# A change to a kernel

A Trainium2 kernel in raw Bass. Each change is traced through the code before it is run; then its result is given, and at the end why.

## The inputs

The reference program's inputs, by name, type and shape:

~~~text
x: float32 [2048, 256]
adj: float32 [2048, 2048]
L0_gnn_W1: float32 [256, 256]
L0_gnn_b1: float32 [256]
L0_gnn_W3: float32 [256, 256]
L0_gnn_b3: float32 [256]
L0_gnn_Wf: float32 [256, 256]
L0_gnn_bf: float32 [256]
L0_ffn_gate_w: float32 [256, 8]
L0_ffn_W1: float32 [8, 256, 1024]
L0_ffn_W2: float32 [8, 1024, 256]
L0_ffn_W3: float32 [8, 256, 1024]
~~~

## The kernel

This version passes the check below. Parts that the changes do not touch are left out, as marked.

~~~python
import concourse.bass as bass
from concourse import mybir
from concourse.alu_op_type import AluOpType as ALU
from contextlib import ExitStack
F32 = mybir.dt.float32
F32R = mybir.dt.float32r
BF16 = mybir.dt.bfloat16
I32 = mybir.dt.int32
U32 = mybir.dt.uint32
ACT = mybir.ActivationFunctionType
AX = mybir.AxisListType
def gnn_and_routed_ffn(nc, x, adj, W1, b1, W3, b3, Wf, bf, gate_w, EW1, EW2, EW3, out):
    P = nc.NUM_PARTITIONS
    N, D = x.shape
    E, _, H = EW1.shape
    KD = D // P
    KH = H // P
    NT = N // P
    CT = 4
    NC = NT // CT
    CW = CT * P
    TOPK = 2
    TILES = (TOPK * N + E * (P - 1)) // P
    EPS = 1e-5
    HW = 512
    RING = 3
    YR = 3
    assert TILES % YR == 0 and NT * E == P and KD == 2
    table = nc.dram_tensor("ffn_in_rows", (N + P, D), F32).ap()
    ctx = ExitStack()
    with ctx:
        def sem(name):
            return ctx.enter_context(nc.semaphore(name))
        KB = 1024
        arena = ctx.enter_context(nc.sbuf_tensor("arena", [P, 202 * KB // 4], F32))
        base = 16512
        def at(name, shape, dtype, kb):
            return nc.alloc_sbuf_tensor_at(name, shape, dtype, offset=base + int(kb * KB))
        adj_s = at("adj_s", [P, NT, N], F32, 0)
        x_in = at("x_in", [P, NT, D], F32, 112)
        Z = at("Z", [P, 2, NT, D], F32R, 128)
        z2 = at("z2", [P, NT, D], F32, 160)
# ... lines 43 to 57 left out
        EWS = 12 * H
# ... lines 59 to 66 left out
        def sb(name, shape, dt):
            return ctx.enter_context(nc.sbuf_tensor(name, shape, dt))
# ... lines 69 to 82 left out
        def cut(*shape):
            n = 1
            for s in shape:
                n *= s
            v = route[:, used[0]:used[0] + n]
            used[0] += n
            if len(shape) == 1:
                return v
            names = " ".join("abcd"[:len(shape)])
            return v.rearrange(f"p ({names}) -> p {names}", **dict(zip("abcd", shape)))
        stats = sb("stats", [P, CT, 6], F32)
        mv = sb("mv", [P, CT, 2], F32)
        std = sb("std", [P, CT], F32)
        rstd = sb("rstd", [P, CT], F32)
        m8 = cut(CT, E)
        ix8 = cut(CT, E).bitcast(U32)
# ... lines 99 to 129 left out
        bank = [ctx.enter_context(nc.psum_tensor(f"bank{i}", [P, HW], F32)) for i in range(8)]
# ... lines 131 to 140 left out
        def token_bank(c, i):
            return (sm + acc[c % 2])[i]
        def oh_slot(c, n):
            m = 2 * CT * c + n
            four = c >= NC - 2
            used = m - 1 if not four or (c == NC - 2 and n < 2) else m - 3
            q, mask, s3 = (oh_q, oh_m, oh_s) if not four or n % 4 < 2 else (oh_q2, oh_m2, oh_s2)
            return q[:, n % 2, :], mask[:, n % 2, :], s3[:, n % 2, :], used
# ... lines 149 to 153 left out
        s_zero = sem("s_zero")
        s_x = [sem(f"s_x_in{g}") for g in range(NC)]
        s_w1 = sem("s_W1_in")
        s_w = sem("s_weights_in")
# ... lines 158 to 162 left out
        s_var = sem("s_var")
        s_xn = sem("s_xn")
        s_xtp = sem("s_xT_psum")
        s_xt = sem("s_xT")
# ... lines 167 to 218 left out
        SLOTS = [NT + (10 if c == NC - 2 else 2) for c in range(NC)]
        HOT = [[NT + k for k in ((10, 10, 11, 11, 12, 12, 13, 13) if c == NC - 2 else (3, 4, 6, 7, 9, 10, 12, 13))]
               for c in range(NC)]
        STEPS = HOT[-1][-1] + 2
        S1 = NC * NT
        block = ctx.enter_context(nc.Block())
        def static(v):
            return isinstance(v, int)
        def expert_load(sp, e, n):
            w = (EW1, EW3, EW2)[n]
            k = (KD, KD, KH)[n]
            one = w[bass.ds(e, 1), :, :].rearrange("o (k p) d -> p (o k) d", k=k)
            sp.dma_start(w_raw[:, n, :].rearrange("p (k d) -> p k d", k=k), one).then_inc(s_raw[n], 16)
        def ew_part(buf, n, lo):
            o = buf * EWS
            if n == 2:
                return ew[:, o + 8 * H + 2 * H * lo:o + 8 * H + 2 * H * (lo + 1)]
            v = ew[:, o + 4 * H * lo:o + 4 * H * (lo + 1)].rearrange("p (k d) -> p k d", k=KD)
            return v[:, :, n * H:(n + 1) * H]
        def raw_part(n):
            raw = w_raw[:, n, :]
            return raw if n == 2 else raw.rearrange("p (k d) -> p k d", k=KD)
        def plan_of(engine, j):
            v = engine.value_load(te_i[0:1, bass.ds(j, 1)], min_val=0, max_val=12 * E * E - 1)
            return v % E, v // E % E, v // (E * E) % 4, v // (4 * E * E)
        def refill(engine, plan, n, third):
            e, _, _, fill = plan
            for buf in range(2):
                with engine.If(fill == buf + 1):
                    third(e + 1, buf, n)
        @block.sync
        def _(sp):
            xv = x.rearrange("(t p) d -> p t d", p=P)
            adj_rows = adj.rearrange("(t p) n -> t p n", p=P)
            def x_load(g):
                sp.dma_start(x_in[:, CT * g:CT * (g + 1), :], xv[:, CT * g:CT * (g + 1), :]).then_inc(s_x[g], 16)
            def weight_load(i, w, done):
                sp.dma_start(Wg[:, i, :, :], w.rearrange("(k p) d -> p k d", p=P)).then_inc(done, 16)
# ... lines 257 to 275 left out
            def residual(c):
                sp.dma_start(x_res[:, :, :], xv[:, CT * c:CT * (c + 1), :]).then_inc(s_xres, 16)
# ... lines 278 to 302 left out
        def _(pool):
            own = [0]
            def settle(ins):
                own[0] += 1
                ins.then_inc(s_pool, 1)
                pool.wait_ge(s_pool, own[0])
            settle(nc.gpsimd.memset(ident[:, :], 0.0))
            nc.gpsimd.affine_select(out=ident[:, :], in_=ident[:, :], compare_op=ALU.not_equal, fill=1.0, base=0,
                                    pattern=[[-1, P]], channel_multiplier=1).then_inc(s_const, 1)
            nc.gpsimd.memset(zero_rows[:, :], 0.0).then_inc(s_const, 1)
            settle(nc.gpsimd.memset(ones_b[:, :], 1.0))
            settle(nc.gpsimd.affine_select(out=tri[:, :], in_=ones_b[:, :], compare_op=ALU.is_gt, fill=0.0, base=0,
                                           pattern=[[1, P]], channel_multiplier=-1))
            nc.gpsimd.iota(iota[:, :], pattern=[[1, P]], base=0, channel_multiplier=0,
                           allow_small_or_imprecise_dtypes=True)
            nc.gpsimd.iota(pcol[:, :], pattern=[[0, 1]], base=0, channel_multiplier=1,
                           allow_small_or_imprecise_dtypes=True)
            nc.gpsimd.iota(vcol[:, :], pattern=[[-P, NT]], base=N, channel_multiplier=-1,
                           allow_small_or_imprecise_dtypes=True).then_inc(s_const, 1)
            settle(nc.gpsimd.memset(m_run[:, :, :], 0.0))
            settle(nc.gpsimd.memset(eq_q[:, :], 1.0))
            settle(nc.gpsimd.affine_select(out=eq_q[:, :], in_=eq_q[:, :], compare_op=ALU.is_ge, fill=0.0, base=0,
                                           pattern=[[-NT, E]], channel_multiplier=1))
            settle(nc.gpsimd.affine_select(out=eq_q[:, :], in_=eq_q[:, :], compare_op=ALU.is_ge, fill=0.0,
                                           base=NT - 1, pattern=[[NT, E]], channel_multiplier=-1)
                   )
            settle(nc.gpsimd.tensor_copy(kq[:, :], pcol[:, :]))
            for e in range(1, E):
                m = nc.gpsimd.tensor_scalar(wt[:, 0:1], pcol[:, :], float(NT * e), float(-NT), ALU.is_ge, ALU.mult)
                settle(m)
                last = nc.gpsimd.tensor_tensor(kq[:, :], kq[:, :], wt[:, 0:1], ALU.add)
                if e < E - 1:
                    settle(last)
            last.then_inc(s_const, 1)
            def split(e, n):
                pool.wait_ge(s_raw[n], 16 * (e + 1))
                nc.gpsimd.tensor_scalar(ew_part(e, n, 0), raw_part(n), 1.0, 0.0, ALU.mult, ALU.add).then_inc(s_whi, 1)
                pool.wait_ge(s_whi, 3 * e + n + 1)
                nc.gpsimd.tensor_tensor(ew_part(e, n, 1), raw_part(n), ew_part(e, n, 0).bitcast(F32),
                                        ALU.subtract).then_inc(s_ew, 1)
            pool.wait_ge(s_lo, S1 + 2 * NT)
            split(0, 0)
            split(0, 1)
            pool.wait_ge(s_lo, S1 + 3 * NT)
            split(0, 2)
            pool.wait_ge(s_lo, 2 * S1)
            for n in range(3):
                split(1, n)
            pool.wait_ge(s_slots, 1)
            pool.wait_ge(s_zero, 32)
            pool.wait_ge(s_xn1st, 16 * NC)
            pool.wait_ge(s_x1st, 16 * NC)
            for j in range(TILES):
                if j >= YR:
                    pool.wait_ge(s_xg[j % YR], 16 * (j // YR))
                nc.gpsimd.indirect_dma_start(
                    out=xg[:, j, :], out_offset=None, in_=table[:, :],
                    in_offset=bass.IndirectOffsetOnAxis(ap=idx[:, j:j + 1], axis=0),
                    bounds_check=N + P - 1).then_inc(s_xg[j % YR], 16)
            def wait_now(which, value):
                pool.wait_ge(which, value)
                pool.sem_inc(s_alone, 1)
            def add_rows(j, u):
                wait_now(s_y, j + 1)
                if not (static(j) and j == 0):
                    wait_now(s_sc, 16 * j)
                nc.gpsimd.indirect_dma_start(
                    out=out[:, :], out_offset=bass.IndirectOffsetOnAxis(ap=idx_st[:, u, :], axis=0),
                    in_=y_st[:, u, :], in_offset=None, bounds_check=N + P - 1,
                    compute_op=ALU.add).then_inc(s_sc, 16)
            for u in range(YR):
                add_rows(u, u)
            pool.wait_ge(s_te, 1)
            with nc.gpsimd.Fori(1, TILES // YR) as i:
                for u in range(YR):
                    j = i * YR + u
                    with nc.gpsimd.If(plan_of(nc.gpsimd, j)[2] == 1):
                        add_rows(j, u)
            for u in range(YR):
                pool.wait_ge(s_xg[u], 16 * (TILES // YR))
            total = nc.gpsimd.value_load(te_i[0:1, TILES + 1:TILES + 2], min_val=E, max_val=TILES)
            pool.wait_ge(s_sc, 16 * total)
        @block.scalar
        def _(act):
            def roots(n):
                act.wait_ge(s_var, n)
                nc.scalar.activation(std[:, :], mv[:, :, 1], ACT.Sqrt).then_inc(s_sqrt, 1)
            def x_T(t):
                act.wait_ge(s_xtp, t + 1)
                if t >= 2:
                    act.wait_ge(s_zp, t - 1)
                nc.scalar.copy(xT[:, t % 2, :, :], x_p[t % 2][:, 0:D].rearrange("p (k n) -> p k n", k=KD)
                               ).then_inc(s_xt, 1)
            def z1_hi(t):
                act.wait_ge(s_zp, t + 1)
                nc.scalar.copy(Z[:, 0, t, :], sm[t % 2][:, 0:D]).then_inc(s_zhi, 1)
            def hi_of_block(s):
                layer, c, jb = s // S1, s % S1 // NT, s % NT
                blk = adj_s[:, CT * c:CT * (c + 1), jb * P:(jb + 1) * P]
                dst = ring[:, s % RING, 0, :].rearrange("p (i n) -> p i n", i=CT)
                if s >= RING:
                    act.wait_ge(s_mm, s - RING + 1)
                if layer == 0:
                    act.wait_ge(s_tp, s + 1)
                    src = tp[s % 2][:, :].rearrange("p (i n) -> p i n", i=CT)
                    nc.scalar.copy(dst, src).then_inc(s_hi, 1)
                    nc.scalar.copy(blk, src).then_inc(s_adjT, 1)
                else:
                    nc.scalar.copy(dst, blk).then_inc(s_hi, 1)
            def hidden(layer, c):
                n = layer * NC + c
                act.wait_ge(s_mm, NT * (n + 1))
                if layer == 0 and c == 0:
                    act.wait_ge(s_zero, 32)
                    act.wait_ge(s_bf, 1)
                if n >= 2:
                    if n - 2 < NC:
                        act.wait_ge(s_z2p, CT * (n - 1))
                    else:
                        act.wait_ge(s_up, CT * (n - 1 - NC))
                for f in range(KD):
                    last = nc.scalar.activation(hT[:, n % 2, f, :], acc[n % 2][f][:, :], ACT.Relu,
                                                bias=bT[:, layer, f:f + 1])
                last.then_inc(s_h, 1)
            def z_hi(t):
                act.wait_ge(s_z2, t + 1)
                act.wait_ge(s_mm, S1 - NT + t + 1)
                nc.scalar.copy(Z[:, 0, t, :], z2[:, t, :]).then_inc(s_zhi, 1)
            def token_work(c, k):
                if k in (3, 4):
                    for i in (2 * k - 6, 2 * k - 5):
                        act.wait_ge(s_up, CT * c + i + 1)
                        if c >= 1:
                            act.wait_ge(s_x1st, 16 * c)
                        nc.scalar.activation(x1[:, i, :], token_bank(c, i)[:, 0:D], ACT.Tanh).then_inc(s_th, 1)
                if k == 7:
                    roots(NC + c + 1)
                if k in (10, 11):
                    for i in (2 * k - 20, 2 * k - 19):
                        act.wait_ge(s_xtp, NT + CT * c + i + 1)
                        nc.scalar.copy(xT[:, i, :, :],
                                       token_bank(c, i)[:, 0:D].rearrange("p (k n) -> p k n", k=KD)).then_inc(s_xt, 1)
                if k == NT:
                    act.wait_ge(s_dlt, c + 1)
                    nc.scalar.activation(ex[:, :], dlt[:, :], ACT.Exp).then_inc(s_exp, 1)
                for n in range(2 * CT):
                    if k == HOT[c][n] + 1:
                        _, mask, s3, _ = oh_slot(c, n)
                        act.wait_ge(s_mask, 2 * CT * c + n + 1)
                        for a in range(2):
                            last = nc.scalar.activation(s3[:, (a + 1) * P:(a + 2) * P], mask, ACT.Copy, scale=whi[:, a, n:n + 1].bitcast(F32))
                        last.then_inc(s_ohw, 1)
            roots(1)
            x_T(0)
            roots(2)
            x_T(1)
            z1_hi(0)
            for s in range(2 * S1):
                layer, c, jb = s // S1, s % S1 // NT, s % NT
                if s == S1:
                    act.wait_ge(s_adjT, S1)
                hi_of_block(s)
                if s == CT:
                    act.wait_ge(s_const, 2)
                    for rows in (table, out):
                        act.dma_start(rows[N:N + P, :], zero_rows[:, :]).then_inc(s_zero, 16)
                if s < NT - 1:
                    if s < NT - 2:
                        x_T(s + 2)
                    z1_hi(s + 1)
                if s in (2, 6):
                    roots(3 + s // 6)
                if jb == 1 and s > NT:
                    n = s // NT - 1
                    hidden(n // NC, n % NC)
                if layer == 0 and c == NC - 1 and 2 <= jb < NT - CT + 2:
                    z_hi(jb - 2)
                if layer == 1 and c == 0 and 5 <= jb < 5 + CT:
                    z_hi(NT - CT + jb - 5)
                if layer == 1 and c >= 2:
                    token_work(c - 2, NT + jb)
                if layer == 1 and c >= 1:
                    token_work(c - 1, jb)
            hidden(1, NC - 1)
            for k in range(NT):
                token_work(NC - 2, NT + k)
                token_work(NC - 1, k)
            for k in range(NT, STEPS):
                token_work(NC - 1, k)
            act.wait_ge(s_exp, NC)
            nc.scalar.activation(dlt[:, :], ex[:, :], ACT.Silu).then_inc(s_alone, 1)
            def xe_hi(j):
                act.wait_ge(s_xep, j + 1)
                if not (static(j) and j == 0):
                    act.wait_ge(s_ab, 2 * j)
                nc.scalar.copy(xeT[:, 0, :, :], xe_p[:, 0:D].rearrange("p (k n) -> p k n", k=KD)).then_inc(s_xehi, 1)
            def y_out(j, u):
                act.wait_ge(s_yp, j + 1)
                if not static(j) or j >= YR:
                    act.wait_ge(s_sc, 16 * (j - YR + 1))
                nc.scalar.copy(idx_st[:, u, :], idx[:, bass.ds(j, 1)])
                nc.scalar.activation(y_st[:, u, :], y_p[:, 0:D], ACT.Copy,
                                     scale=wt[:, bass.ds(j, 1)]).then_inc(s_y, 1)
            def third_hi(e, buf, n):
                act.wait_ge(s_raw[n], 16 * (e + 1))
                nc.scalar.copy(ew_part(buf, n, 0), raw_part(n)).then_inc(s_whi, 1)
            def tile(j, u, plan=None):
                for h in range(2):
                    if plan:
                        refill(nc.scalar, plan, h, third_hi)
                    act.wait_ge(s_ab, 2 * j + h + 1)
                    if not (static(j) and j == 0):
                        act.wait_ge(s_he, 2 * j + h - 1)
                    nc.scalar.activation(sil[:, h, :], up_p[h][:, :], ACT.Silu).then_inc(s_sil, 1)
                if not (static(j) and j == TILES - 1):
                    xe_hi(j + 1)
                if not (static(j) and j == 0):
                    y_out(j - 1, (u - 1) % YR)
                for h in range(2):
                    act.wait_ge(s_hep, 2 * j + h + 1)
                    nc.scalar.copy(heT[:, 0, CT * h:CT * (h + 1), :],
                                   heT_p[h][:, :].rearrange("p (k n) -> p k n", k=CT)).then_inc(s_hehi, 1)
            def guarded(j, u):
                plan = plan_of(nc.scalar, j)
                with nc.scalar.If(plan[2] == 1):
                    tile(j, u, plan)
                with nc.scalar.If(plan[2] == 2):
                    y_out(j - 1, (u - 1) % YR)
                refill(nc.scalar, plan, 2, third_hi)
            xe_hi(0)
            act.wait_ge(s_te, 1)
            tile(0, 0)
            act.wait_ge(s_ew, 6)
            for u in range(1, YR):
                plan = plan_of(nc.scalar, u)
                tile(u, u, plan)
                refill(nc.scalar, plan, 2, third_hi)
            with act.Fori(1, TILES // YR) as i:
                for u in range(YR):
                    guarded(i * YR + u, u)
            with nc.scalar.If(plan_of(nc.scalar, TILES)[2] == 2):
                y_out(TILES - 1, YR - 1)
        @block.vector
        def _(dve):
            own = [0]
            def settle(ins):
                own[0] += 1
                ins.then_inc(s_dve, 1)
                dve.wait_ge(s_dve, own[0])
            def stats_of(src, tiles):
                for i in tiles:
                    last = nc.vector.bn_stats(stats[:, i, :], src(i))
                settle(last)
            def spread():
                for i in range(CT):
                    last = nc.vector.bn_aggr(mv[:, i, :], stats[:, i, :])
                settle(last)
                nc.vector.tensor_scalar(mv[:, :, 1], mv[:, :, 1], EPS, None, ALU.add).then_inc(s_var, 1)
            def roots(n):
                dve.wait_ge(s_sqrt, n)
                settle(nc.vector.reciprocal(rstd[:, :], std[:, :]))
            def x_norm(g):
                dve.wait_ge(s_x[g], 16)
                stats_of(lambda i: x_in[:, CT * g + i, :], range(CT))
                spread()
                roots(g + 1)
                for i in range(CT):
                    v = x_in[:, CT * g + i, :]
                    last = nc.vector.tensor_scalar(v, v, mv[:, i, 0:1], rstd[:, i:i + 1], ALU.subtract, ALU.mult)
                last.then_inc(s_xn, 1)
            def z1_lo(t):
                dve.wait_ge(s_zhi, t + 1)
                nc.vector.tensor_tensor(Z[:, 1, t, :], sm[t % 2][:, 0:D], Z[:, 0, t, :].bitcast(F32),
                                        ALU.subtract).then_inc(s_zlo, 1)
            def lo_of_block(s):
                layer, c, jb = s // S1, s % S1 // NT, s % NT
                if layer == 0:
                    dve.wait_ge(s_adjT, s + 1)
                else:
                    dve.wait_ge(s_hi, s + 1)
                hi = ring[:, s % RING, 0, :].bitcast(F32).rearrange("p (i n) -> p i n", i=CT)
                lo = ring[:, s % RING, 1, :].rearrange("p (i n) -> p i n", i=CT)
                src = adj_s[:, CT * c:CT * (c + 1), jb * P:(jb + 1) * P]
                nc.vector.tensor_tensor(lo, src, hi, ALU.subtract).then_inc(s_lo, 1)
            def z_lo(t):
                dve.wait_ge(s_zhi, NT + t + 1)
                nc.vector.tensor_tensor(Z[:, 1, t, :], z2[:, t, :], Z[:, 0, t, :].bitcast(F32),
                                        ALU.subtract).then_inc(s_zlo, 1)
            def z2_out(t):
                dve.wait_ge(s_z2p, t + 1)
                nc.vector.tensor_copy(z2[:, t, :], sm[t % 2][:, 0:D]).then_inc(s_z2, 1)
            def bc(v, n):
                return v.unsqueeze(len(v.shape)).to_broadcast(list(v.shape) + [n])
            def mark(ins):
                own[0] += 1
                return ins.then_inc(s_dve, 1)
            def marked():
                dve.wait_ge(s_dve, own[0])
            def tile_counts(n):
                tq = tmp_j[:, 0:2 * E].rearrange("p (a e) -> p a e", a=2)
                if n == 0:
                    dve.wait_ge(s_cnt, 1)
                    mark(nc.vector.tensor_scalar(cnt_i[:, :], cnt_p, float(P - 1), None, ALU.add))
                    mark(nc.vector.memset(end[:, :], 1.0))
                if n == 1:
                    marked()
                    mark(nc.vector.tensor_scalar(cnt_i[:, :], cnt_i[:, :], P.bit_length() - 1, None,
                                                 ALU.logical_shift_right))
                if n == 2:
                    marked()
                    settle(nc.vector.tensor_copy(cnt[:, :], cnt_i[:, :]))
                    mark(nc.vector.tensor_scalar(tl[:, 1, :], cnt[:, :], 1.0, None, ALU.max))
                if n == 3:
                    marked()
                    settle(nc.vector.tensor_tensor_scan(cnt[:, :], end[:, :], tl[:, 1, :], 0.0, ALU.mult, ALU.add))
                    mark(nc.vector.tensor_copy(end[:, :], cnt[:, :]))
                if n == 4:
                    marked()
                    settle(nc.vector.tensor_tensor(tl[:, 0, :], end[:, :], tl[:, 1, :], ALU.subtract))
                    for a in range(2):
                        mark(nc.vector.tensor_tensor(tq[:, a, :], tl[:, a, :], eq_q[:, :], ALU.mult))
                if n == 5:
                    marked()
                    mark(nc.vector.tensor_reduce(sq[:, :], tq, AX.X, ALU.add))
                if n == 6:
                    marked()
                    mark(nc.vector.tensor_scalar(sq[:, 0:1], sq[:, 0:1], kq[:, :], 1.0, ALU.add, ALU.add))
                    mark(nc.vector.tensor_tensor(sq[:, 1:2], kq[:, :], sq[:, 1:2], ALU.is_lt))
                if n == 7:
                    marked()
                    settle(nc.vector.tensor_scalar(sq[:, 0:1], sq[:, 0:1], sq[:, 1:2], -1.0, ALU.mult, ALU.add))
                    settle(nc.vector.tensor_scalar(sel[:, 0:TILES], iota[:, 0:TILES], sq[:, 0:1], None,
                                                   ALU.is_equal))
            def one_hot(c, n):
                m = 2 * CT * c + n
                t = CT * c + n % CT
                if n == 0:
                    dve.wait_ge(s_qs, c + 1)
                q, mask, s3, mapped = oh_slot(c, n)
                if c == NC - 2 and n in (2, 3):
                    dve.wait_ge(s_mm, 2 * S1)
                elif mapped > 0:
                    dve.wait_ge(s_inf, mapped)
                nc.vector.tensor_scalar(q, iota[:, :], qf[:, n:n + 1], None, ALU.is_equal)
                nc.vector.tensor_scalar(mask, iota[:, :], sf[:, n:n + 1], None, ALU.is_equal).then_inc(s_mask, 1)
                nc.vector.tensor_scalar(s3[:, 0:P], iota[:, :], sf[:, n:n + 1], vcol[:, t:t + 1],
                                        ALU.is_equal, ALU.mult).then_inc(s_oh, 1)
                if c == NC - 1:
                    tile_counts(n)
            def token_work(c, k):
                for i in {4: (0, 1), 5: (2,), 6: (3,)}.get(k, ()):
                    dve.wait_ge(s_th, CT * c + i + 1)
                    dve.wait_ge(s_xres, 16 * (c + 1))
                    nc.vector.tensor_tensor(x1[:, i, :], x1[:, i, :], x_res[:, i, :], ALU.add).then_inc(s_x1, 1)
                    dve.wait_ge(s_x1, CT * c + i + 1)
                    stats_of(lambda i: x1[:, i, :], [i])
                if k == 6:
                    spread()
                if k == 8:
                    roots(NC + c + 1)
                if k in (8, 9):
                    for i in (2 * k - 16, 2 * k - 15):
                        nc.vector.tensor_scalar(xn1[:, i, :], x1[:, i, :], mv[:, i, 0:1], rstd[:, i:i + 1],
                                                ALU.subtract, ALU.mult).then_inc(s_xn1, 1)
                if k == NT - 2:
                    dve.wait_ge(s_gate, CT * (c + 1))
                    g = gate_p.rearrange("p (i e) -> p i e", e=E)
                    for i in range(CT):
                        last = nc.vector.max(out=m8[:, i, :], in_=g[:, i, :])
                    settle(last)
                    for i in range(CT):
                        last = nc.vector.max_index(out=ix8[:, i, :], in_max=m8[:, i, :], in_values=g[:, i, :])
                    settle(last)
                    nc.vector.tensor_tensor(dlt[:, :], m8[:, :, 1], m8[:, :, 0], ALU.subtract).then_inc(s_dlt, 1)
                    nc.vector.tensor_copy(idxf[:, :, :], ix8[:, :, 0:2].rearrange("p i k -> p k i")).then_inc(s_idxf, 1)
                if k == NT - 1:
                    dve.wait_ge(s_idxf, c + 1)
                    io = iota[:, 0:E].unsqueeze(1).to_broadcast([P, 2 * CT, E])
                    ohv = oh[:, :, :, :].rearrange("p k i e -> p (k i) e")
                    settle(nc.vector.tensor_tensor(ohv, io, bc(idxf.rearrange("p k i -> p (k i)"), E), ALU.is_equal))
                    if c >= 1:
                        settle(nc.vector.tensor_copy(m_run[:, 0, :], m_run[:, CT, :]))
                    mb = m_bf[:, 0, :].rearrange("p (i e) -> p i e", e=E)
                    settle(nc.vector.tensor_tensor(mb, oh[:, 0, :, :], oh[:, 1, :, :], ALU.add))
                    for i in range(CT):
                        settle(nc.vector.tensor_tensor(m_run[:, i + 1, :], m_run[:, i, :], mb[:, i, :], ALU.add))
                    nc.vector.tensor_copy(m_bf[:, 2, 0:E], m_run[:, CT, :])
                    nc.vector.tensor_copy(m_bf[:, 1, :].rearrange("p (i e) -> p i e", e=E),
                                          m_run[:, 0:CT, :]).then_inc(s_m, 1)
                if k == SLOTS[c]:
                    dve.wait_ge(s_pos, c + 1)
                    for k2 in range(2):
                        last = nc.vector.tensor_tensor(ohpos[:, k2, :, :], oh[:, k2, :, :],
                                                       pos_p.rearrange("p (i e) -> p i e", e=E), ALU.mult)
                    settle(last)
                    settle(nc.vector.tensor_reduce(posk[:, :, :], ohpos[:, :, :, :], AX.X, ALU.add))
                    dve.wait_ge(s_exp, c + 1)
                    nc.vector.tensor_scalar(wk[:, 1, :], ex[:, :], 1.0, None, ALU.add)
                    settle(nc.vector.scalar_tensor_tensor(
                        out=gsl[:, :], in0=idxf.rearrange("p k i -> p (k i)"), scalar=float(N),
                        in1=posk.rearrange("p k i -> p (k i)"), op0=ALU.mult, op1=ALU.add))
                    shift = P.bit_length() - 1
                    nc.vector.reciprocal(wk[:, 0, :], wk[:, 1, :])
                    nc.vector.tensor_scalar(qi[:, :], gsl[:, :], shift, None, ALU.logical_shift_right)
                    settle(nc.vector.tensor_scalar(si[:, :], gsl[:, :], P - 1, None, ALU.bitwise_and))
                    nc.vector.tensor_tensor(wk[:, 1, :], ex[:, :], wk[:, 0, :], ALU.mult)
                    nc.vector.tensor_copy(qf[:, :], qi[:, :])
                    settle(nc.vector.tensor_copy(sf[:, :], si[:, :]))
                    wkf = wk.rearrange("p k i -> p (k i)")
                    settle(nc.vector.tensor_copy(whi[:, 0, :], wkf))
                    nc.vector.tensor_tensor(whi[:, 1, :], wkf, whi[:, 0, :].bitcast(F32),
                                            ALU.subtract).then_inc(s_qs, 1)
                for n in range(2 * CT):
                    if k == HOT[c][n]:
                        one_hot(c, n)
            def split_bf():
                dve.wait_ge(s_w, 7 * 16)
                sign = bf_sign[:, :]
                nc.vector.tensor_scalar(one_rows[:, :], iota[0:2, :], 0.0, 1.0, ALU.mult, ALU.add)
                nc.vector.tensor_scalar(sign, pcol[0:2, :], -2.0, 1.0, ALU.mult, ALU.add)
                settle(nc.vector.tensor_copy(bf_hi[:, :], bf_in[:, :]))
                settle(nc.vector.tensor_scalar(bf_hi[:, :], bf_hi[:, :].bitcast(F32), sign, None, ALU.mult))
                nc.vector.scalar_tensor_tensor(out=bf_parts[:, :], in0=bf_in[:, :], scalar=pcol[0:2, :],
                                               in1=bf_hi[:, :].bitcast(F32), op0=ALU.mult, op1=ALU.add).then_inc(s_bf, 1)
            dve.wait_ge(s_const, 3)
            x_norm(0)
            x_norm(1)
            z1_lo(0)
            for s in range(2 * S1):
                layer, c, jb = s // S1, s % S1 // NT, s % NT
                if s == S1:
                    dve.wait_ge(s_adjT, S1)
                lo_of_block(s)
                if s < NT - 1:
                    z1_lo(s + 1)
                if s in (2, 6):
                    x_norm(2 + s // 6)
                if s == NT - 2:
                    dve.wait_ge(s_const, 4)
                    split_bf()
                if layer == 0 and c >= 1 and jb in (3, 4):
                    z2_out(CT * (c - 1) + 2 * jb - 6)
                    z2_out(CT * (c - 1) + 2 * jb - 5)
                if layer == 1 and c == 0 and jb in (3, 4):
                    z2_out(NT - CT + 2 * jb - 6)
                    z2_out(NT - CT + 2 * jb - 5)
                if layer == 0 and c == NC - 1 and 2 <= jb < NT - CT + 2:
                    z_lo(jb - 2)
                if layer == 1 and c == 0 and 5 <= jb < 5 + CT:
                    z_lo(NT - CT + jb - 5)
                if layer == 1 and c >= 2:
                    token_work(c - 2, NT + jb)
                if layer == 1 and c >= 1:
                    token_work(c - 1, jb)
            for k in range(NT):
                token_work(NC - 2, NT + k)
                token_work(NC - 1, k)
            for k in range(NT, STEPS):
                token_work(NC - 1, k)
            dve.wait_ge(s_inf, 2 * NT)
            nc.vector.tensor_copy(info[:, 0, :], info_p[:, 0:P]).then_inc(s_sel, 1)
            settle(nc.vector.tensor_copy(info[:, 1, :], info_p[:, P:2 * P]))
            nc.vector.tensor_tensor(info[:, 1, :], info[:, 1, :], info_p[:, 2 * P:3 * P], ALU.add).then_inc(s_sel, 1)
            dve.wait_ge(s_selp, 1)
            pad = tmp_j[:, 640:640 + TILES]
            settle(nc.vector.tensor_scalar(pad, sel_p, 0.0, pcol[:, :], ALU.is_equal, ALU.mult))
            nc.vector.scalar_tensor_tensor(out=idx[:, :], in0=pad, scalar=float(N), in1=sel_p,
                                           op0=ALU.add, op1=ALU.subtract).then_inc(s_slots, 1)
            dve.wait_ge(s_selp, 2)
            nc.vector.tensor_copy(wt[:, :], wt_p)
            TU = TILES + 1
            cmp = tmp_j[0:1, 16:16 + TU * (E - 1)].rearrange("p (j e) -> p j e", e=E - 1)
            te, use, fill, wk_t = (te_f[:, a, :] for a in range(4))
            ej = end[0:1, 0:E - 1].unsqueeze(1).to_broadcast([1, TU, E - 1])
            settle(nc.vector.tensor_tensor(cmp, ej, bc(iota[0:1, 0:TU], E - 1), ALU.is_le))
            nc.vector.tensor_scalar(use, iota[0:1, 0:TU], end[0:1, E - 1:E], None, ALU.is_lt)
            nc.vector.tensor_scalar(wk_t, iota[0:1, 0:TU], end[0:1, E - 1:E], 2.0, ALU.is_equal, ALU.mult)
            settle(nc.vector.tensor_reduce(te, cmp, AX.X, ALU.add))
            nc.vector.tensor_tensor(use, use, wk_t, ALU.add)
            nc.vector.memset(fill[:, 0:1], 0.0)
            settle(nc.vector.tensor_scalar(te_i[:, 0:TU], te, 1.0, None, ALU.add))
            nc.vector.tensor_tensor(fill[:, 1:TU], te[:, 1:TU], te[:, 0:TU - 1], ALU.subtract)
            nc.vector.tensor_scalar(wk_t, te, float(E - 2), None, ALU.is_le)
            settle(nc.vector.tensor_scalar(te_i[:, 0:TU], te_i[:, 0:TU], 1, None, ALU.bitwise_and))
            settle(nc.vector.tensor_tensor(fill, fill, wk_t, ALU.mult))
            settle(nc.vector.tensor_copy(wk_t, te_i[:, 0:TU]))
            settle(nc.vector.scalar_tensor_tensor(out=fill, in0=wk_t, scalar=1.0, in1=fill,
                                                  op0=ALU.add, op1=ALU.mult))
            settle(nc.vector.scalar_tensor_tensor(out=fill, in0=fill, scalar=4.0, in1=use,
                                                  op0=ALU.mult, op1=ALU.add))
            settle(nc.vector.tensor_scalar(fill, fill, float(E), None, ALU.mult))
            settle(nc.vector.tensor_tensor(fill[:, 1:TU], fill[:, 1:TU], te[:, 0:TU - 1], ALU.add))
            settle(nc.vector.scalar_tensor_tensor(out=te_i[:, 0:TU], in0=fill, scalar=float(E), in1=te,
                                                  op0=ALU.mult, op1=ALU.add))
            nc.vector.tensor_copy(te_i[:, TU:TU + 1], end[0:1, E - 1:E]).then_inc(s_te, 1)
            def row_copy(j, u, i):
                dve.wait_ge(s_xg[u], 16 * (i + 1))
                if not (static(j) and j == 0):
                    dve.wait_ge(s_xep, j)
                nc.vector.tensor_copy(xs[:, :], xg[:, bass.ds(j, 1), :].rearrange("p o d -> p (o d)")).then_inc(s_xs, 1)
            def xe_lo(j):
                dve.wait_ge(s_xehi, j + 1)
                nc.vector.tensor_tensor(xeT[:, 1, :, :], xe_p[:, 0:D].rearrange("p (k n) -> p k n", k=KD),
                                        xeT[:, 0, :, :].bitcast(F32), ALU.subtract).then_inc(s_xelo, 1)
            def third_lo(e, buf, n):
                dve.wait_ge(s_whi, 3 * e + n + 1)
                nc.vector.tensor_tensor(ew_part(buf, n, 1), raw_part(n), ew_part(buf, n, 0).bitcast(F32),
                                        ALU.subtract).then_inc(s_ew, 1)
            def tile(j, u, i, plan=None):
                if not (static(j) and j == TILES - 1):
                    row_copy(j + 1, (u + 1) % YR, i + (u + 1) // YR)
                if plan:
                    refill(nc.vector, plan, 0, third_lo)
                for h in range(2):
                    dve.wait_ge(s_sil, 2 * j + h + 1)
                    if not (static(j) and j == 0):
                        dve.wait_ge(s_hep, 2 * j)
                    nc.vector.tensor_tensor(he[:, h * HW:(h + 1) * HW], sil[:, h, :], up_p[2 + h][:, :],
                                            ALU.mult).then_inc(s_he, 1)
                if plan:
                    refill(nc.vector, plan, 1, third_lo)
                if not (static(j) and j == TILES - 1):
                    xe_lo(j + 1)
                for h in range(2):
                    dve.wait_ge(s_hehi, 2 * j + h + 1)
                    nc.vector.tensor_tensor(heT[:, 1, CT * h:CT * (h + 1), :],
                                            heT_p[h][:, :].rearrange("p (k n) -> p k n", k=CT),
                                            heT[:, 0, CT * h:CT * (h + 1), :].bitcast(F32),
                                            ALU.subtract).then_inc(s_helo, 1)
            def guarded(j, u, i):
                plan = plan_of(nc.vector, j)
                with nc.vector.If(plan[2] == 1):
                    tile(j, u, i, plan)
                refill(nc.vector, plan, 2, third_lo)
            dve.wait_ge(s_te, 1)
            row_copy(0, 0, 0)
            xe_lo(0)
            tile(0, 0, 0)
            dve.wait_ge(s_ew, 6)
            for u in range(1, YR):
                plan = plan_of(nc.vector, u)
                tile(u, u, 0, plan)
                refill(nc.vector, plan, 2, third_lo)
            with dve.Fori(1, TILES // YR - 1) as i:
                for u in range(YR):
                    guarded(i * YR + u, u, i)
            for u in range(YR):
                guarded(TILES - YR + u, u, TILES // YR - 1)
        @block.tensor
        def _(pe):
            pe.wait_ge(s_const, 3)
            pe.wait_ge(s_w1, 16)
            def x_T(t):
                pe.wait_ge(s_xn, t // CT + 1)
                if t >= 2:
                    pe.wait_ge(s_xt, t - 1)
                for k in range(KD):
                    last = nc.tensor.transpose(x_p[t % 2][:, k * P:(k + 1) * P], x_in[:, t, k * P:(k + 1) * P],
                                               ident[:, :])
                last.then_inc(s_xtp, 1)
            def z1_rows(t):
                pe.wait_ge(s_xt, t + 1)
                if t >= 2:
                    pe.wait_ge(s_zlo, t - 1)
                for k in range(KD):
                    last = nc.tensor.matmul(sm[t % 2][:, 0:D], xT[:, t % 2, k, :], Wg[:, 0, k, :],
                                            start=(k == 0), stop=(k == KD - 1))
                last.then_inc(s_zp, 1)
            def transpose_block(s):
                c, jb = s // NT, s % NT
                if jb == 0:
                    for par in range(2):
                        pe.wait_ge(s_adj[par], 16 * (CT * (c + 1) // 2))
                if s >= 2:
                    pe.wait_ge(s_adjT, s - 1)
                for i in range(CT):
                    last = nc.tensor.transpose(tp[s % 2][:, i * P:(i + 1) * P],
                                               adj_s[:, CT * c + i, jb * P:(jb + 1) * P], ident[:, :])
                last.then_inc(s_tp, 1)
            def product(s):
                n, jb = s // NT, s % NT
                pe.wait_ge(s_lo, s + 1)
                if n == 0:
                    pe.wait_ge(s_zlo, jb + 1)
                if n == NC:
                    pe.wait_ge(s_zlo, NT + jb + 1)
                if jb == 0 and n >= 2:
# ... lines 890 to 901 left out
            def z2_rows(t):
                c = t // CT
                pe.wait_ge(s_h, c + 1)
                if t >= 2:
                    pe.wait_ge(s_z2, t - 1)
                for k in range(KD):
                    last = nc.tensor.matmul(sm[t % 2][:, 0:D], hT[:, c % 2, k, (t % CT) * P:(t % CT + 1) * P],
                                            Wg[:, 1, k, :], start=(k == 0), stop=(k == KD - 1))
                last.then_inc(s_z2p, 1)
            def slot_map(c, n):
                m = 2 * CT * c + n
                pe.wait_ge(s_oh, m + 1)
                pe.wait_ge(s_ohw, m + 1)
                q, _, s3, _ = oh_slot(c, n)
                nc.tensor.matmul(info_p[:, 0:3 * P], q, s3, start=(m == 0),
                                 stop=(m == 2 * NT - 1)).then_inc(s_inf, 1)
# ... lines 918 to 986 left out
            def rows_T(j):
                pe.wait_ge(s_xs, j + 1)
                if not (static(j) and j == 0):
                    pe.wait_ge(s_xelo, j)
                for k in range(KD):
                    last = nc.tensor.transpose(xe_p[:, k * P:(k + 1) * P], xs[:, k * P:(k + 1) * P], ident[:, :])
                last.then_inc(s_xep, 1)
            def three(out_ap, k0, k1, stat, w_at):
                for k in range(k0, k1):
                    for sl, wl in ((0, 0), (0, 1), (1, 0)):
                        last = nc.tensor.matmul(out_ap, stat[:, sl, k, :], w_at(k, wl),
                                                start=(k == k0 and sl == wl == 0), stop=(k == k1 - 1 and sl == 1))
                return last
            def up_from(j, buf):
                for h in range(2):
                    if not (static(j) and j == 0):
                        pe.wait_ge(s_he, 2 * j - 1 + h)
                    for m in range(2):
                        o = buf * EWS + m * H + h * HW
                        last = three(up_p[2 * m + h][:, :], 0, KD, xeT,
                                     lambda k, lo: ew[:, o + 4 * H * lo + 2 * H * k:][:, 0:HW])
                    last.then_inc(s_ab, 1)
            def down_from(buf):
                o = buf * EWS + 8 * H
                three(y_p[:, 0:D], 0, KH, heT, lambda k, lo: ew[:, o + 2 * H * lo + D * k:][:, 0:D]).then_inc(s_yp, 1)
            def up(j, e):
                pe.wait_ge(s_ew, 3 * e + 2)
                pe.wait_ge(s_xelo, j + 1)
                side = e % 2
                for buf in range(2):
                    with nc.tensor.If(side == buf):
                        up_from(j, buf)
            def down(j, e):
                pe.wait_ge(s_ew, 3 * e + 3)
                pe.wait_ge(s_helo, 2 * j + 2)
                if not (static(j) and j == 0):
                    pe.wait_ge(s_y, j)
                if static(e):
                    down_from(e % 2)
                    return
                side = e % 2
                for buf in range(2):
                    with nc.tensor.If(side == buf):
                        down_from(buf)
            def hidden_T(j):
                for h in range(2):
                    pe.wait_ge(s_he, 2 * j + h + 1)
                    for k in range(CT):
                        last = nc.tensor.transpose(heT_p[h][:, k * P:(k + 1) * P],
                                                   he[:, (CT * h + k) * P:(CT * h + k + 1) * P], ident[:, :])
                    last.then_inc(s_hep, 1)
            def outputs_before(j, plan):
                with nc.tensor.If(plan[2] > 0):
                    down(j - 1, plan[1])
            def middle(j, plan, last=False):
                outputs_before(j, plan)
                following = plan_of(nc.tensor, j + 1)
                with nc.tensor.If(plan[2] == 1):
                    hidden_T(j)
                with nc.tensor.If(following[2] == 1):
                    up(j + 1, following[0])
                    if last:
                        pe.wait_ge(s_xelo, TILES)
                    else:
                        rows_T(j + 2)
                return following
# ... lines 1053 to 1072 left out
_INS = ['x', 'adj', 'L0_gnn_W1', 'L0_gnn_b1', 'L0_gnn_W3', 'L0_gnn_b3', 'L0_gnn_Wf', 'L0_gnn_bf', 'L0_ffn_gate_w',
        'L0_ffn_W1', 'L0_ffn_W2', 'L0_ffn_W3']
def kernel(**inputs):
# ... lines 1076 to 1080 left out
    for name in _INS:
        a = np.ascontiguousarray(inputs[name])
        arrays[f"in_{name}"] = a
        args.append(nc.dram_tensor(f"in_{name}", a.shape, mybir.dt.from_np(a.dtype), kind="ExternalInput").ap())
    n, d = inputs['x'].shape
    o = nc.dram_tensor("out_0", (n + nc.NUM_PARTITIONS, d), F32, kind="ExternalOutput").ap()
# ... lines 1087 to 1090 left out
~~~

## The check

Each version is built for the chip and then run in the instruction-level simulator with its race detector on. The run must end, and the outputs must be finite and agree with the reference within bounds. A version can fail by a data race, a semaphore race, a deadlock, NaN or inf, wrong values, a read of memory that it has not written, or a refusal by the build. The simulator fills memory that was never written with NaN and refuses most reads of bytes that still belong to an earlier tile.

## Change 1, to the kernel above

~~~diff
--- before.py
+++ after.py
@@ -454,7 +454,6 @@
                         last.then_inc(s_ohw, 1)
             roots(1)
             x_T(0)
-            roots(2)
             x_T(1)
             z1_hi(0)
             for s in range(2 * S1):
@@ -462,6 +461,8 @@
                 if s == S1:
                     act.wait_ge(s_adjT, S1)
                 hi_of_block(s)
+                if s < NT - CT and s % CT == 2:
+                    roots(2 + s // CT)
                 if s == CT:
                     act.wait_ge(s_const, 2)
                     for rows in (table, out):
@@ -470,8 +471,6 @@
                     if s < NT - 2:
                         x_T(s + 2)
                     z1_hi(s + 1)
-                if s in (2, 6):
-                    roots(3 + s // 6)
                 if jb == 1 and s > NT:
                     n = s // NT - 1
                     hidden(n // NC, n % NC)
@@ -561,15 +560,19 @@
             def roots(n):
                 dve.wait_ge(s_sqrt, n)
                 settle(nc.vector.reciprocal(rstd[:, :], std[:, :]))
-            def x_norm(g):
-                dve.wait_ge(s_x[g], 16)
-                stats_of(lambda i: x_in[:, CT * g + i, :], range(CT))
-                spread()
-                roots(g + 1)
-                for i in range(CT):
-                    v = x_in[:, CT * g + i, :]
-                    last = nc.vector.tensor_scalar(v, v, mv[:, i, 0:1], rstd[:, i:i + 1], ALU.subtract, ALU.mult)
-                last.then_inc(s_xn, 1)
+            def x_norm(g, part):
+                if part < 2:
+                    dve.wait_ge(s_x[g], 16)
+                    stats_of(lambda i: x_in[:, CT * g + i, :], (2 * part, 2 * part + 1))
+                if part == 1:
+                    spread()
+                if part == 2:
+                    roots(g + 1)
+                    for i in range(CT):
+                        v = x_in[:, CT * g + i, :]
+                        last = nc.vector.tensor_scalar(v, v, mv[:, i, 0:1], rstd[:, i:i + 1],
+                                                       ALU.subtract, ALU.mult)
+                    last.then_inc(s_xn, 1)
             def z1_lo(t):
                 dve.wait_ge(s_zhi, t + 1)
                 nc.vector.tensor_tensor(Z[:, 1, t, :], sm[t % 2][:, 0:D], Z[:, 0, t, :].bitcast(F32),
@@ -725,8 +728,8 @@
                 nc.vector.scalar_tensor_tensor(out=bf_parts[:, :], in0=bf_in[:, :], scalar=pcol[0:2, :],
                                                in1=bf_hi[:, :].bitcast(F32), op0=ALU.mult, op1=ALU.add).then_inc(s_bf, 1)
             dve.wait_ge(s_const, 3)
-            x_norm(0)
-            x_norm(1)
+            for part in range(3):
+                x_norm(0, part)
             z1_lo(0)
             for s in range(2 * S1):
                 layer, c, jb = s // S1, s % S1 // NT, s % NT
@@ -735,8 +738,8 @@
                 lo_of_block(s)
                 if s < NT - 1:
                     z1_lo(s + 1)
-                if s in (2, 6):
-                    x_norm(2 + s // 6)
+                if s // CT < NC - 1 and s % CT != CT - 1 and s < NT:
+                    x_norm(1 + s // CT, s % CT)
                 if s == NT - 2:
                     dve.wait_ge(s_const, 4)
                     split_bf()
~~~

### Trace

1. The diff, hunk by hunk.
   - ACT preamble: `roots(2)` between `x_T(0)` and `x_T(1)` is removed (`s_var`, `s_sqrt`, `mv`, `std`).
   - ACT loop: `if s < NT - CT and s % CT == 2: roots(2 + s // CT)` is added straight after `hi_of_block(s)`.
   - ACT loop: the old `roots(3 + s // 6)` at s in (2, 6), after `z1_hi`, is removed.
   - DVE `x_norm(g)` becomes `x_norm(g, part)`: parts 0 and 1 do statistics on two tiles each, part 1 also `spread()`, part 2 does `roots` and the normalisation with `s_xn` (`stats`, `mv`, `rstd`, `x_in`).
   - DVE preamble: only group 0 is normalised; `x_norm(1)` is removed.
   - DVE loop: `x_norm(1 + s // CT, s % CT)` after `z1_lo(s + 1)`, for s % 4 in 0, 1, 2, replacing `x_norm(2 + s // 6)` at s in (2, 6).

2. The constants. `CT = 4`. The old calls `roots(1)`, `roots(2)` and `roots(3 + s // 6)` at s = 2 and 6 give roots 1 to 4, one per group, so NC = 4 and NT = 16.
   - New ACT roots: s = 2, 6, 10 give 2, 3, 4; s < 12 cuts it there.
   - New DVE: s = 0, 1, 2 give group 1; s = 4, 5, 6 group 2; s = 8, 9, 10 group 3; s // 4 < 3 stops it.
   - Totals of `s_var`, `s_sqrt` and `s_xn` remain 4 in this phase, so the later `roots(NC + c + 1)` counts still hold.

3. Are the shared small buffers still ordered?
   - `stats`: part 0 writes slots 0 and 1 and settles; part 1 writes slots 2 and 3 and settles, so all four rows have completed before `bn_aggr` reads them. No other user of `stats` sits between those calls: `token_work` starts in layer 1.
   - `mv`: `spread()` of group 1 rewrites it at s = 1. ACT's earlier Sqrt read was waited for by `dve.wait_ge(s_sqrt, 1)` in part 2 of group 0. The normalising reads of `mv` by DVE come earlier on the same queue, and the settles of group 1's parts 0 and 1 on that queue lie between and are waited for before `spread()`.
   - `std`: `roots(2)` writes it only after `s_var` 2, which follows the settled reciprocal of group 0 on DVE. That closes these buffers.

4. Does the normalised data reach its readers? PE's `x_T(t)` has `pe.wait_ge(s_xn, t // CT + 1)`, so tiles 0 to 3 need `s_xn` 1 and tile 4 needs `s_xn` 2. `last.then_inc(s_xn, 1)` occurs only in part 2, so no unnormalised tile can be transposed. Values are safe; the remaining question is when the second increment arrives.

5. First trips, s = 0 and s = 1.
   - Before the loop: DVE parts 0 to 2 of group 0 give `s_var` 1; ACT `roots(1)` gives `s_sqrt` 1; DVE then gives `s_xn` 1. ACT `x_T(0)`, `x_T(1)` and `z1_hi(0)` need only tiles 0 and 1. `z1_hi(0)` gives `s_zhi` 1, which lets `z1_lo(0)` go.
   - s = 0: ACT does `hi_of_block(0)`, `x_T(2)`, `z1_hi(1)`, giving `s_zhi` 2. DVE does `lo_of_block(0)`, `z1_lo(1)` (waits for 2), then group 1 part 0.
   - s = 1: ACT does `hi_of_block(1)`, `x_T(3)`, `z1_hi(2)`, giving `s_zhi` 3. DVE does `lo_of_block(1)`, `z1_lo(2)` (waits for 3), then part 1, which raises `s_var` to 2.
   Tiles 2 and 3 are in group 0, so these trips need only `s_xn` 1. The PE issue loop is left out, so the exact interleaving there is not visible; nothing printed blocks these trips.

6. Trip s = 2 on ACT, in program order: `hi_of_block(2)`; `roots(2)`, whose `act.wait_ge(s_var, 2)` is met by DVE's s = 1 trip, giving `s_sqrt` 2; then `x_T(s + 2)` = `x_T(4)`; then `z1_hi(3)`.
   - `x_T(4)` begins with `act.wait_ge(s_xtp, t + 1)`, so `s_xtp` must be 5.
   - Only PE's `x_T` is printed as raising `s_xtp` in this phase, once per tile. The fifth comes from tile 4, which waits for `s_xn` 2.

7. Trip s = 2 on DVE, in program order: `lo_of_block(2)`; `z1_lo(s + 1)` = `z1_lo(3)`; then `x_norm(1, 2)`.
   - `z1_lo(3)` begins with `dve.wait_ge(s_zhi, t + 1)`, so `s_zhi` must be 4.
   - After the s = 1 trip `s_zhi` stands at 3. The fourth increment is ACT's `z1_hi(3)`, placed after `x_T(4)`. The other raiser, `z_hi`, runs only from the last chunk of layer 0.
   - `x_norm(1, 2)`, which alone takes `s_xn` from 1 to 2, stands behind `z1_lo(3)`.

8. Does this close into a cycle? ACT `z1_hi(3)` is behind ACT `x_T(4)`. That waits for PE tile 4. Tile 4 waits for `s_xn` 2. That comes from DVE `x_norm(1, 2)`, behind DVE `z1_lo(3)`, which waits for ACT `z1_hi(3)`. Every edge is either a printed wait or the program order of one engine's stream, where a wait holds up what follows it. The left-out PE loop cannot break it, since its `x_T` contains the `s_xn` wait wherever it is called.

9. Why the earlier placement escaped: groups 0 and 1 were both normalised before the loop, and `x_norm(2)` at s = 2 served `x_T(8)`, which ACT reaches only at s = 6. That left four trips of slack. The new schedule finishes group 1 in the very trip whose ACT side already wants tile 4. Groups 2 and 3 repeat the pattern: at s = 6, `x_T(8)` against `z1_lo(7)`; at s = 10, `x_T(12)` against `z1_lo(11)`.

10. Remaining places. The moved `roots` on ACT stands before `x_T`, so it is not itself in the cycle: `s_var` 2 arrives at s = 1. The split operands are slices and scalars of the same kinds and memories as before, and no buffer grows, so no build refusal is indicated.

11. Weighing. The buffer orderings of step 3 close, and no wrong data is passed on. The three-engine cycle of steps 6 to 8 depends on no timing and is met at s = 2, before any output is produced. The forecast is that the run stops there with ACT, DVE and PE waiting on each other.

Verdict before the run: it deadlocks (chance of passing: 2 in 100).

### Result

The version deadlocked.

~~~text
DeadlockException: Deadlock detected!
simulate(): machine quiescent with 17 timeline(s) still parked — deadlock:
  core 0 I-124: parked on SemWait { wait: SyncWait { sync_type: semaphore, id: 118, ant_name: Some("s_z_psum"), wait_mode: sem_ge_imm, wait_value: Some(16), wait_reg: None }, receive_overhead_ns: 0 }
  core 0 I-2074: parked on SemWait { wait: SyncWait { sync_type: semaphore, id: 119, ant_name: Some("s_z_hi"), wait_mode: sem_ge_imm, wait_value: Some(4), wait_reg: None }, receive_overhead_ns: 7 }
  core 0 I-243: parked on SemWait { wait: SyncWait { sync_type: semaphore, id: 123, ant_name: Some("s_ring_lo"), wait_mode: sem_ge_imm, wait_value: Some(96), wait_reg: None }, receive_overhead_ns: 8 }
  core 0 I-4123: parked on SemWait { wait: SyncWait { sync_type: semaphore, id: 115, ant_name: Some("s_xn"), wait_mode: sem_ge_imm, wait_value: Some(2), wait_reg: None }, receive_overhead_ns: 12 }
[cut]
~~~

## Trying a fix

Step 8 names the cycle. I-2074's `s_z_hi` 4 is DVE's `z1_lo(3)`, and the `s_xn` 2 entry is PE's tile 4. The message is cut before any `s_xtp` line. The second `s_xn` increment must precede `z1_lo(3)`; one trip earlier also allows for unprinted PE lookahead, in all groups.

~~~diff
--- before.py
+++ after.py
@@ -462,5 +462,5 @@
                     act.wait_ge(s_adjT, S1)
                 hi_of_block(s)
-                if s < NT - CT and s % CT == 2:
+                if s < NT - CT and s % CT == 1:
                     roots(2 + s // CT)
                 if s == CT:
@@ -732,4 +732,5 @@
                 x_norm(0, part)
             z1_lo(0)
+            x_norm(1, 0)
             for s in range(2 * S1):
                 layer, c, jb = s // S1, s % S1 // NT, s % NT
@@ -737,8 +738,8 @@
                     dve.wait_ge(s_adjT, S1)
                 lo_of_block(s)
+                if s + 1 < NT - CT and (s + 1) % CT != CT - 1:
+                    x_norm(1 + (s + 1) // CT, (s + 1) % CT)
                 if s < NT - 1:
                     z1_lo(s + 1)
-                if s // CT < NC - 1 and s % CT != CT - 1 and s < NT:
-                    x_norm(1 + s // CT, s % CT)
                 if s == NT - 2:
                     dve.wait_ge(s_const, 4)
~~~

Part 1 now falls at s = 0, 4, 8 and part 2 at 1, 5, 9, each ahead of that trip's `z1_lo`; ACT's `roots` move to 1, 5, 9. `s_xn` 2, 3, 4 therefore precede the trips that want tiles 4, 8, 12, and every total stays 4. `stats`, `mv` and `std` keep their ordering. The remaining risk is the left-out PE loop: a longer lookahead there could still close a cycle, though that seems unlikely. Chance of passing: 88 in 100.

The patched version passed the check.

The pass confirms that the patched schedule clears the cycle; it was not run on a chip. It cures the fault but adds more order than the printed waits need: either the swap before `z1_lo` or the shift by one trip would do. The allowance for PE lookahead was a guess at left-out lines. Given up: group 1's part 0 returns before the loop, so `lo_of_block(0)` stands behind the wait for `s_x[1]`.

## Why change 1 failed

The rule is that a queue must not wait for something that depends on work placed later in the same queue. Here DVE's program order at s = 2 sets it: the last part of group 1 stands behind `z1_lo(3)`. The old kernel was protected by `x_norm(1)` before the loop.

A chip would hang too: the waits can never be met, and the Trainium skill's page on debugging hangs lists an unsatisfiable set of semaphore waits as a cause. Not run there.

The trace in hindsight. The forecast was right. Steps 6 to 8 decided it, and the message shows the waits on `s_xn` and `s_zhi` with the values they gave. Steps 5 and 8 touched the left-out PE loop; the result settles that PE does reach its `s_xn` wait. The patched version settles that the unseen order allows group 1 to finish ahead of `z1_lo(2)`, one trip earlier. The repeats at s = 6 and s = 10 in step 9 follow from the code but were not seen, since the failing run stops at s = 2.

To carry over. When work is moved from a preamble into a pipelined loop, find the first trip in which another engine needs its result, and check that on its own queue the work stands before any wait that can be met only after that result has been used, whether by the engine that reads it or by a further engine that waits for that one.
